# A change to a kernel

A Trainium2 kernel in raw Bass. Each change is traced through the code before it is run; then its result is given, and at the end why.

## The inputs

From the reference program:

~~~python
kernel_name = 'mk_adaln_ffn_d2_seqx_r2_24ee36'
~~~

The reference program's inputs, by name, type and shape:

~~~text
x: float32 [8, 1024, 512]
cond_1024: float32 [8, 512]
L0_cond_W: float32 [512, 1024]
L0_cond_b: float32 [512]
L0_cond_alpha: float32 [512]
L0_ffn_weight_int8: int8 [512, 512]
L0_ffn_weight_scale: float32 [512, 1]
L0_ffn_bias: float32 [512]
L1_cond_weight: float32 [512, 512]
L1_ffn_norm_weight: float32 [512]
L1_ffn_router_w: float32 [8, 512]
L1_ffn_router_b: float32 [8]
L1_ffn_fc1_w: float32 [8, 2048, 512]
L1_ffn_fc1_b: float32 [8, 2048]
L1_ffn_fc2_w: float32 [8, 512, 2048]
L1_ffn_fc2_b: float32 [8, 512]
~~~

## The kernel

This version passes the check below. Parts that the changes do not touch are left out, as marked.

~~~python
import concourse.bass as bass
from concourse import mybir
from contextlib import ExitStack
def adaln_ffn_kernel(nc, x_scan, x_feat, cond_t, wh_t, wz_t, gate_bias, alpha, q_weight_t, q_vecs,
                     mod_w, mod_w_t, norm_w_t, norm_w_row, router_t, router_b, fc1_t, fc1_b,
                     fc2_t, fc2_b, out):
    f32, f16, bf16 = mybir.dt.float32, mybir.dt.float16, mybir.dt.bfloat16
    i32, u32 = mybir.dt.int32, mybir.dt.uint32
    ALU = mybir.AluOpType
    ACT = mybir.ActivationFunctionType
    AX = mybir.AxisListType
    P = 128
    B, S, H = 8, 1024, 512
    K = H // P
    T = B * S
    NT = T // P
    E, FF = 8, 2048
    F = FF // P
    CAP = T // E
    CT = CAP // P
    SB = 16
    NBLK = S // SB
    TT = 512
    SUB = TT // P
    ROUND = 1.5 * 2.0 ** 23
    EXP_ONE = 1 << 23
    BITS = 30
    GATHER = 5
    ABSMAX = bass.bass_isa.ReduceOp.absmax
    def bc(ap, shape):
        return ap.to_broadcast(shape)
    with ExitStack() as ctx:
        def sem(name):
            return ctx.enter_context(nc.semaphore(name))
        ARENA = 53200
        arena = ctx.enter_context(nc.sbuf_tensor("arena", [P, ARENA], f32))
        banks = [ctx.enter_context(nc.psum_tensor(f"bank{n}", [P, 512], f32)) for n in range(8)]
        class Region:
            def __init__(self, at):
                self.at = at
            def take(self, words, dt=f32):
                lo, self.at = self.at, self.at + words
                assert self.at <= ARENA, self.at
                view = arena[:, lo:self.at]
                return view if dt == f32 else view.bitcast(dt)
        keep = Region(0)
        ident = keep.take(P)
        small = keep.take(64)
        ones_f = keep.take(P)
# ... lines 50 to 52 left out
        EXPERTS_AT = keep.at
# ... lines 54 to 64 left out
        AFTER_KEEP = keep.at
        scan = Region(AFTER_KEEP)
        hs = scan.take(B * K * S).rearrange("p (b k t) -> p b k t", b=B, k=K)
        AFTER_HS = scan.at
        wh_hi = scan.take(K * H // 2, f16).rearrange("p (k o) -> p k o", k=K)
        wh_lo = scan.take(K * H // 2, f16).rearrange("p (k o) -> p k o", k=K)
        wz = scan.take(K * H).rearrange("p (k o) -> p k o", k=K)
        xblk = [scan.take(SB * K * B).rearrange("p (t k b) -> p t k b", t=SB, k=K) for _ in range(2)]
        hring = [scan.take(SB * K * B).rearrange("p (t k b) -> p t k b", t=SB, k=K) for _ in range(2)]
        h_hi = scan.take(K * B // 2, f16).rearrange("p (k b) -> p k b", k=K)
        h_lo = scan.take(K * B // 2, f16).rearrange("p (k b) -> p k b", k=K)
        gate = scan.take(K * B)
        gz = scan.take(K * B)
        hv = scan.take(K * B)
        lh = scan.take(K * B)
        leak = scan.take(K * B)
        h0 = scan.take(K * B).rearrange("p (k b) -> p k b", k=K)
        gb_row = scan.take(H)
        hmax = scan.take(NBLK)
        nw_bc = keep_nw
        pro = Region(AFTER_KEEP)
        wh = pro.take(K * H).rearrange("p (k o) -> p k o", k=K)
        mod_sq = pro.take(K * H).rearrange("p (k o) -> p k o", k=K)
        mod_t = pro.take(K * H).rearrange("p (k o) -> p k o", k=K)
        ysq = pro.take(K * B).rearrange("p (k b) -> p k b", k=K)
# ... lines 90 to 153 left out
        xn_rows = nc.dram_tensor("xn_rows", [T, H], f32, kind="Internal").ap()
# ... lines 155 to 160 left out
        xblk_in = [sem(f"xblk_in{p}") for p in range(2)]
        pre_ready = sem("pre_ready")
        gate_ready = sem("gate_ready")
        v_ready = sem("v_ready")
        hi_ready = sem("hi_ready")
        h_ready = sem("h_ready")
        lo_ready = sem("lo_ready")
        lh_ready = sem("lh_ready")
        max_taken = sem("max_taken")
        split_ready = sem("split_ready")
        states_moved = sem("states_moved")
        gz_ready = sem("gz_ready")
        aux_in = sem("aux_in")
        aux_ready = sem("aux_ready")
        aux_done = sem("aux_done")
        aux_root = sem("aux_root")
        aux_free = sem("aux_free")
        hmax_in = sem("hmax_in")
# ... lines 179 to 222 left out
        def chain(ins):
            chain.n += 1
            ins.then_inc(dve_step, 1)
            nc.vector.wait_ge(dve_step, chain.n)
        chain.n = 0
        def pchain(ins):
            pchain.n += 1
            ins.then_inc(pool_step, 1)
            nc.gpsimd.wait_ge(pool_step, pchain.n)
        pchain.n = 0
        sq_ready = sem("sq_ready")
        eps_ready = sem("eps_ready")
        load_turn = sem("load_turn")
        row_turn = sem("row_turn")
        hmax_ready = sem("hmax_ready")
        q_raw = sem("q_raw")
        hi_hot_ready = sem("hi_hot_ready")
        got_ready = sem("got_ready")
        ident_ready = sem("ident_ready")
        d_flat = d_rows.rearrange("p b o -> p (b o)")
        ys_flat = ys.rearrange("p k b -> p (k b)")
        vals_flat = vals.rearrange("p e t v -> p (e t v)")
        w_flat = w_all.rearrange("p e c -> p (e c)")
        idx_flat = idx_all.rearrange("p e c -> p (e c)")
        flags_row = flags.rearrange("p e t -> p (e t)")
        x_feat3 = x_feat.rearrange("p (k t) -> p k t", k=K)
        block = ctx.enter_context(nc.Block())
        EPS_D, EPS_N = 1e-8, 1e-5
        LOADS = 5
        AUX_LOADS = 8
        ACC = banks[0:2]
        TRB = banks[2:4]
        XCB = banks[4:6]
        LGB = banks[6:8]
        @block.sync
        def _(sp):
            for dst, src in ((wh, wh_t), (wz, wz_t), (gb_row[0:1, :], gate_bias), (h0, cond_t),
                             (alpha_sb, alpha)):
                sp.dma_start(dst, src).then_inc(loaded, 16)
            for dst, src in ((mod_sb, mod_w), (mod_t, mod_w_t), (nw_t, norm_w_t), (rt_t, router_t),
                             (qw_words, q_weight_t), (vecs[:, 0:2 * K], q_vecs),
                             (nw_bc, norm_w_row.broadcast_to([P, H])), (rb_sb, router_b.broadcast_to([P, E]))):
                sp.dma_start(dst, src).then_inc(aux_in, 16)
            def load_block(n, par):
                if not (isinstance(n, int) and n < 2):
                    sp.wait_ge(lh_ready, (n - 1) * SB + 1)
                sp.dma_start(xblk[par].rearrange("p t k b -> p (t k b)"),
                             x_scan[:, bass.ds(n * (SB * K * B), SB * K * B)]).then_inc(xblk_in[par], 16)
            load_block(0, 0)
            load_block(1, 1)
            with sp.Fori(1, NBLK // 2) as i:
                for par in range(2):
                    load_block(2 * i + par, par)
            with sp.Fori(0, B) as b:
                for s in range(2 * SUB):
                    u, par = b * (2 * SUB) + s, s % 2
                    sp.wait_ge(orow_ready, u + 1)
                    sp.dma_start(out[bass.ds(u * P, P), :], orow[par]).then_inc(out_stored[par], 16)
                    sp.wait_ge(xn_ready, u + 1)
                    sp.dma_start(xn_rows[bass.ds(u * P, P), :], yrow[par]).then_inc(xn_stored[par], 16)
            sp.wait_ge(idx_ready, E)
            def load_expert(e, par, first=False):
                rows = e * P if isinstance(e, int) else sp.snap(e * P)
                if not isinstance(e, int):
                    sp.wait_ge(mid_ready, (e - 1) * (2 * F))
                    sp.sem_inc(load_turn, 1)
                    sp.wait_ge(y_sum, (e - 1) * CT)
                    sp.sem_inc(load_turn, 1)
                sp.dma_start(fc1_bias[par], fc1_b[bass.ds(rows, P), :]).then_inc(bias_in[par], 16)
                sp.dma_start(fc2_bias[par], fc2_b[bass.ds(e, 1), :].broadcast_to([P, H])).then_inc(bias_in[par], 16)
                if not first:
                    sp.wait_ge(fc1_done, e)
                sp.dma_start(fc1_sb.rearrange("p k f -> p (k f)"), fc1_t[bass.ds(rows, P), :]).then_inc(fc1_in, 16)
                if not first:
                    sp.wait_ge(fc2_done, e)
                sp.dma_start(fc2_sb.rearrange("p f o -> p (f o)"), fc2_t[bass.ds(rows, P), :]).then_inc(fc2_in, 16)
            load_expert(0, 0, first=True)
            load_expert(1, 1)
            with sp.Fori(1, E // 2) as i:
                load_expert(2 * i, 0)
                load_expert(2 * i + 1, 1)
            sp.wait_ge(out_stored[0], 16 * NT // 2)
            sp.wait_ge(out_stored[1], 16 * NT // 2)
            for c in range(4):
                sp.wait_ge(ye_stored[c], 16 * E * CT // 4)
        def pe_block(n, par, more=True):
            pz = banks[par][:, :].rearrange("p (t m b) -> p t m b", t=SB, m=K)
            nxt = banks[1 - par][:, :].rearrange("p (t m b) -> p t m b", t=SB, m=K)
            queue = zw_products(nxt, xblk[1 - par]) if more else []
            for s in range(SB):
                def product(w, h):
                    for m in range(K):
                        for k in range(K):
                            ins = nc.tensor.matmul(pz[:, s, m, :], w[:, k, m * P:(m + 1) * P], h[:, k, :],
                                                   start=False, stop=False, skip_group_check=True)
                    return ins
                nc.tensor.wait_ge(hi_ready, n * SB + s + 1)
                product(wh_hi, h_hi)
                product(wh_lo, h_hi)
                nc.tensor.wait_ge(lo_ready, n * SB + s + 1)
                product(wh_hi, h_lo).then_inc(pre_ready, 1)
                if more and s == 3:
                    nc.tensor.wait_ge(xblk_in[1 - par], zw_in_value(n, par))
                if s >= 3:
                    for _ in range(2):
                        if queue:
                            queue.pop(0)()
        def zw_in_value(n, par):
            if isinstance(n, int):
                return 16 * ((n + 1) // 2 + 1)
            return 8 * (n - par) + 16 * (par + 1)
        def zw_products(bank, x):
            todo = []
            for m in range(K):
                def bias(m=m):
                    nc.tensor.matmul(bank[:, :, m, :], gb_row[0:1, m * P:(m + 1) * P], ones_f[0:1, :],
                                     start=(m == 0), stop=False, skip_group_check=True)
                todo.append(bias)
                for k in range(K):
                    def prod(m=m, k=k):
                        nc.tensor.matmul(bank[:, :, m, :], wz[:, k, m * P:(m + 1) * P], x[:, :, k, :],
                                         start=False, stop=False, skip_group_check=True)
                    todo.append(prod)
            return todo
        def pe_quant(t):
            nc.tensor.wait_ge(q_ready, t + 1)
            for m in range(K):
                if not (isinstance(t, int) and t == 0 and m < 2):
                    nc.tensor.wait_ge(ffn_ready, t * K + m - 1)
                for k in range(K):
                    ins = nc.tensor.matmul(ACC[m % 2][:, :], qw_sb[:, k, m * P:(m + 1) * P], q_sb[:, k, :],
                                           start=(k == 0), stop=(k == K - 1))
                ins.then_inc(acc_ready, 1)
        def pe_tile(b, half, more=True):
            t = b * 2 + half
            if more:
                pe_quant(t + 1)
            nc.tensor.wait_ge(xp_ready, (t + 1) * K)
            nc.tensor.wait_ge(wb_ready, b + 1)
            x = xt[half]
            for s in range(SUB):
                u, par = t * SUB + s, s % 2
                first = isinstance(t, int) and t == 0 and s < 2
                if not first:
                    nc.tensor.wait_ge(y_ready, u - 1)
                for k in range(K):
                    ins = nc.tensor.matmul(XCB[par][:, :], x[:, k, s * P:(s + 1) * P], wb[:, k, :],
                                           start=(k == 0), stop=(k == K - 1))
                ins.then_inc(xc_ready, 1)
                if not first:
                    nc.tensor.wait_ge(lg_used, u - 1)
                for k in range(K):
                    ins = nc.tensor.matmul(LGB[par][:, 0:P], x[:, k, s * P:(s + 1) * P], route_sb[:, k, :],
                                           start=(k == 0), stop=(k == K - 1))
                ins.then_inc(lg_ready, 1)
                if not first:
                    nc.tensor.wait_ge(orow_ready, u - 1)
                for k in range(K):
                    ins = nc.tensor.transpose(TRB[par][:, k * P:(k + 1) * P], x[:, k, s * P:(s + 1) * P], ident)
                ins.then_inc(tr_ready, 1)
        def pe_xe_t(e):
            nc.tensor.wait_ge(xe_in, (e + 1) * (16 * CT))
            for c in range(CT):
                if not (isinstance(e, int) and e == 0 and c < 2):
                    nc.tensor.wait_ge(xtr_moved, e * CT + c - 1)
                for k in range(K):
                    ins = nc.tensor.transpose(banks[c % 2][:, k * P:(k + 1) * P],
                                              xe_row[:, c, k * P:(k + 1) * P], ident)
                ins.then_inc(xtr_ready, 1)
        def pe_expert(e, more=True):
            nc.tensor.wait_ge(fc1_in, (e + 1) * 16)
            nc.tensor.wait_ge(xtr_moved, (e + 1) * CT)
            for f in range(F):
                for half in range(2):
                    j = 2 * f + half
                    if not (isinstance(e, int) and e == 0 and j < 4):
                        nc.tensor.wait_ge(mid_ready, e * (2 * F) + j - 3)
                    for k in range(K):
                        ins = nc.tensor.matmul(banks[4 + j % 4][:, :], fc1_sb[:, k, f * P:(f + 1) * P],
                                               xe_t[:, k, half * 512:(half + 1) * 512],
                                               start=(k == 0), stop=(k == K - 1))
                    ins.then_inc(mid_pre, 1)
            nc.tensor.wait_ge(mid_pre, (e + 1) * (2 * F))
            pe_sem_inc(fc1_done)
            if more:
                pe_xe_t(e + 1)
            nc.tensor.wait_ge(fc2_in, (e + 1) * 16)
            nc.tensor.wait_ge(mid_ready, (e + 1) * (2 * F))
            for c in range(CT):
                if not (isinstance(e, int) and e == 0 and c < 2):
                    nc.tensor.wait_ge(y_sum, e * CT + c - 1)
                for f in range(F):
                    ins = nc.tensor.matmul(banks[2 + c % 2][:, :], mid[:, f, c * P:(c + 1) * P], fc2_sb[:, f, :],
                                           start=(f == 0), stop=(f == F - 1))
                ins.then_inc(y_pre, 1)
            nc.tensor.wait_ge(y_pre, (e + 1) * CT)
            pe_sem_inc(fc2_done)
        def pe_sem_inc(x):
            nc.tensor.sem_inc(x, 1)
        def pe_prefix(n):
            nc.tensor.wait_ge(flag_ready, n + 1)
            nc.tensor.matmul(banks[2][:, :], tri, flags_row, start=True, stop=True)
            nc.tensor.matmul(banks[3][:, :], ones_b, flags_row, start=True, stop=True).then_inc(rank_done, 1)
        @block.tensor
        def _(pe):
            pe.wait_ge(aux_ready, 1)
            for m in range(K):
                for k in range(K):
# ... lines 431 to 434 left out
            for b in range(B):
                if b >= 2:
                    pe.wait_ge(aux_root, b)
                for k in range(K):
                    ins = nc.tensor.matmul(banks[3 + b % 2][:, :], ysq_wide[:, k, b, :], mod_sq[:, k, :],
                                           start=(k == 0), stop=(k == K - 1))
                ins.then_inc(aux_done, 1)
            pe.wait_ge(aux_ready, 2)
            for ic in range(K):
                for k in range(K):
                    ins = nc.tensor.matmul(banks[5][:, ic * B * E:(ic + 1) * B * E],
                                           mod_t[:, k, ic * P:(ic + 1) * P], g_t[:, k, :, :],
                                           start=(ic == 0 and k == 0), stop=(ic == K - 1 and k == K - 1),
                                           skip_group_check=True)
            ins.then_inc(aux_done, 1)
            pe.wait_ge(split_ready, 1)
            pe.wait_ge(xblk_in[0], 16)
            for f in zw_products(banks[0][:, :].rearrange("p (t m b) -> p t m b", t=SB, m=K), xblk[0]):
                f()
            for m in range(K):
                for k in range(K):
                    nc.tensor.matmul(banks[0][:, m * B:(m + 1) * B], wh[:, k, m * P:(m + 1) * P],
                                     h0[:, k, :], start=False, stop=False, skip_group_check=True)
            with pe.Fori(0, NBLK // 2 - 1) as i:
                pe_block(2 * i, 0)
                pe_block(2 * i + 1, 1)
            pe_block(NBLK - 2, 0)
            pe_block(NBLK - 1, 1, more=False)
            pe.wait_ge(gate_ready, S)
            pe.wait_ge(ident_ready, 1)
            pe_quant(0)
            pe_tile(0, 0)
            pe_tile(0, 1)
            with pe.Fori(1, B - 1) as b:
                pe_tile(b, 0)
# ... lines 470 to 472 left out
            with pe.Fori(0, BITS) as i:
                pe.wait_ge(cnt_ready, i + 1)
                nc.tensor.matmul(banks[0][:, 0:E], ones_b, cnt, start=True, stop=True).then_inc(count_done, 1)
            pe.wait_ge(cnt_ready, BITS + 1)
            nc.tensor.matmul(banks[0][:, 0:E], ones_b, cnt, start=True, stop=True).then_inc(count_done, 1)
            pe_prefix(0)
            pe_prefix(1)
            with pe.Fori(0, E // 2) as i:
                for par in range(2):
                    pe.wait_ge(hot_ready, 2 * i + par + 1)
                    for t in range(NT):
                        ins = nc.tensor.matmul(banks[4 + par][:, 0:GATHER * CT], onehot[par][:, t, :],
# ... lines 485 to 487 left out
            pe_expert(0)
            with pe.Fori(1, E - 1) as e:
                pe_expert(e)
            pe_expert(E - 1, more=False)
        def act_block(n, par):
            for s in range(SB):
                pz = banks[par][:, s * K * B:(s + 1) * K * B]
                nc.scalar.wait_ge(pre_ready, n * SB + s + 1)
                nc.scalar.activation(gate, pz, ACT.Sigmoid, scale=small[:, 1:2]).then_inc(gate_ready, 1)
                nc.scalar.wait_ge(v_ready, n * SB + s + 1)
                nc.scalar.activation(h_hi.rearrange("p k b -> p (k b)"), hv, ACT.Tanh).then_inc(hi_ready, 1)
                if s == 0 and not (isinstance(n, int) and n < 2):
                    nc.scalar.wait_ge(states_moved, n - 1)
                    nc.scalar.wait_ge(max_taken, n - 1)
                nc.scalar.activation(hring[par][:, s].rearrange("p k b -> p (k b)"), hv, ACT.Tanh).then_inc(h_ready, 1)
        def act_chunks(t):
            for m in range(K):
                nc.scalar.wait_ge(acc_ready, t * K + m + 1)
                if not (isinstance(t, int) and t == 0 and m < 2):
                    nc.scalar.wait_ge(xp_ready, t * K + m - 1)
                nc.scalar.activation(ffn[m % 2], ACC[m % 2][:, :], ACT.Identity, bias=vecs[:, K + m:K + m + 1],
                                     scale=vecs[:, 2 * K + m:2 * K + m + 1]).then_inc(ffn_ready, 1)
        def act_tile(b, half, more=True):
            t = b * 2 + half
            if more:
                act_chunks(t + 1)
            for s in range(SUB):
# ... lines 515 to 520 left out
                nc.scalar.activation(ss[:, 2 + par:3 + par], ss[:, par:par + 1], ACT.Sqrt, bias=small[:, 11:12],
                                     scale=1.0 / H).then_inc(root_ready, 1)
                nc.scalar.wait_ge(tr_ready, u + 1)
                if not (isinstance(t, int) and t == 0 and s < 2):
                    nc.scalar.wait_ge(out_stored[par], out_value(b, half, s))
                nc.scalar.activation(orow[par], TRB[par][:, :], ACT.Copy).then_inc(orow_ready, 1)
        def out_value(b, half, s):
            return b * (16 * SUB) + 16 * ((half * SUB + s) // 2)
        def bias_value(e, par):
            return (e - par) * 16 + 32
        @block.scalar
        def _(act):
# ... lines 533 to 536 left out
            for b in range(B):
                act.wait_ge(aux_done, b + 2)
                nc.scalar.activation(d_rows[:, b, :], banks[3 + b % 2][:, :], ACT.Sqrt,
                                     bias=small[:, 10:11]).then_inc(aux_root, 1)
            act.wait_ge(split_ready, 1)
            act_block(0, 0)
            act_block(1, 1)
# ... lines 544 to 557 left out
            def mid_half(e, par):
                nc.scalar.wait_ge(bias_in[par], bias_value(e, par))
                for f in range(F):
                    for half in range(2):
                        j = 2 * f + half
                        nc.scalar.wait_ge(mid_pre, e * (2 * F) + j + 1)
                        nc.scalar.activation(mid[:, f, half * 512:(half + 1) * 512], banks[4 + j % 4][:, :],
                                             ACT.Gelu, bias=fc1_bias[par][:, f:f + 1]).then_inc(mid_ready, 1)
            with act.Fori(0, E // 2) as i:
                mid_half(2 * i, 0)
                mid_half(2 * i + 1, 1)
        def dve_block(n, par):
            v = nc.vector
            for s in range(SB):
                xs = xblk[par][:, s].rearrange("p k b -> p (k b)")
                hr = hring[par][:, s].rearrange("p k b -> p (k b)")
                v.wait_ge(gate_ready, n * SB + s + 1)
                if s == 0:
                    v.wait_ge(xblk_in[par], 8 * (n - par) + 16)
                v.tensor_tensor(gz, gate, xs, ALU.mult).then_inc(gz_ready, 1)
                v.wait_ge(gz_ready, n * SB + s + 1)
                v.wait_ge(lh_ready, n * SB + s + 1)
                v.tensor_tensor(hv, gz, lh, ALU.add).then_inc(v_ready, 1)
                v.wait_ge(h_ready, n * SB + s + 1)
                v.tensor_tensor(h_lo.rearrange("p k b -> p (k b)"), hr, h_hi.rearrange("p k b -> p (k b)"),
                                ALU.subtract).then_inc(lo_ready, 1)
                v.tensor_tensor(lh, hr, leak, ALU.mult).then_inc(lh_ready, 1)
            v.tensor_reduce(hmax[:, bass.ds(n, 1)], hring[par].rearrange("p t k b -> p (t k b)"), AX.X, ALU.max,
                            apply_absolute_value=True).then_inc(max_taken, 1)
        def dve_quant(b, half, t):
            v = nc.vector
            hb = hs[:, b, :, half * TT:(half + 1) * TT] if isinstance(b, int) else \
                hs[:, bass.ds(b, 1), :, half * TT:(half + 1) * TT].rearrange("p b k t -> p (b k) t")
            if not (isinstance(t, int) and t == 0):
                v.wait_ge(acc_ready, t * K)
            v.tensor_scalar(hb, hb, vecs[:, 3 * K:3 * K + 1], ROUND, ALU.mult, ALU.add).then_inc(q_raw, 1)
            v.wait_ge(q_raw, t + 1)
            v.tensor_scalar(q_sb, hb, ROUND, 127.0, ALU.subtract, ALU.min).then_inc(q_ready, 1)
        def dve_add(b, half, t):
            v = nc.vector
            v.wait_ge(xt_in[half], b * 16 + 16)
            for m in range(K):
                v.wait_ge(ffn_ready, t * K + m + 1)
                v.tensor_tensor(xt[half][:, m, :], xt[half][:, m, :], ffn[m % 2], ALU.add).then_inc(xp_ready, 1)
        def dve_finish(b, u, par):
            v = nc.vector
            v.wait_ge(root_ready, u + 1)
            v.reciprocal(rstd[:, bass.ds(u, 1)], ss[:, 2 + par:3 + par]).then_inc(rstd_ready, 1)
            v.wait_ge(rstd_ready, u + 1)
            v.scalar_tensor_tensor(yrow[par], yrow[par], rstd[:, bass.ds(u, 1)], nw_bc, ALU.mult,
                                   ALU.mult).then_inc(xn_ready, 1)
            v.wait_ge(lg_ready, u + 1)
            v.tensor_scalar(probs[:, bass.ds(u * E, E)], LGB[par][:, bass.ds(b * E, E)], rstd[:, bass.ds(u, 1)],
                            None, ALU.mult).then_inc(lg_used, 1)
        def dve_tile(b, half, quant=True, add=True):
            v = nc.vector
            t = b * 2 + half
# ... lines 615 to 632 left out
        def drow(b):
            return d_flat[:, bass.ds(b * H, H)]
        def ys_of(k, b):
            return ys_flat[:, bass.ds(b + k * B, 1)]
        def dve_count(c):
            v = nc.vector
        def dve_prefix(n):
            v = nc.vector
            v.wait_ge(rank_done, n + 1)
            chain(v.tensor_copy(tot.rearrange("p e t -> p (e t)"), banks[3][:, :]))
            for e in range(E):
                ins = v.tensor_tensor_scan(cum[:, e, :], ones64, tot[:, e, :], 0.0, ALU.mult, ALU.add)
            chain(ins)
            chain(v.tensor_tensor(cum, cum, tot, ALU.subtract))
            chain(v.tensor_tensor(rank.rearrange("p e t -> p (e t)"), banks[2][:, :],
                                  cum.rearrange("p e t -> p (e t)"), ALU.add))
        @block.vector
        def _(dve):
# ... lines 651 to 684 left out
            chain(v.tensor_reduce(small[:, 3:4], wz, AX.XY, ALU.max, apply_absolute_value=True))
            v.tensor_tensor(small[:, 4:5], small[:, 2:3], small[:, 3:4], ALU.max).then_inc(wmax_in, 1)
            v.wait_ge(wmax_out, 1)
            scale_bits = small[:, 6:7].bitcast(i32)
# ... lines 689 to 693 left out
            v.tensor_scalar(gb_row[0:1, :], gb_row[0:1, :], small[0:1, 0:1], None, ALU.mult)
            chain(v.tensor_scalar(wh, wh, small[:, 0:1], None, ALU.mult))
            chain(v.tensor_copy(wh_hi, wh))
            chain(v.tensor_tensor(wh_lo, wh, wh_hi, ALU.subtract))
            chain(v.tensor_scalar(alpha_sb, alpha_sb, -1.0, 1.0, ALU.mult, ALU.add))
            chain(v.tensor_copy(leak.rearrange("p (k b) -> p k b", k=K), bc(alpha_sb[:, :, None], [P, K, B])))
            chain(v.tensor_tensor(lh, leak, h0.rearrange("p k b -> p (k b)"), ALU.mult))
            v.memset(h_lo, 0.0)
            chain(v.memset(h_hi, 0.0))
            for x in (hi_ready, lo_ready, lh_ready, split_ready):
                dve.sem_inc(x, 1)
            with dve.Fori(0, NBLK // 2) as i:
                dve_block(2 * i, 0)
                dve_block(2 * i + 1, 1)
            v.wait_ge(max_taken, NBLK)
            v.tensor_reduce(small[:, 12:13], hmax, AX.X, ALU.max).then_inc(hmax_in, 1)
            v.wait_ge(hmax_out, 1)
            chain(v.tensor_scalar(small[:, 14:15], small[:, 13:14], 1.0 / 127.0, 1e-5, ALU.mult, ALU.max))
            v.reciprocal(vecs[:, 3 * K:3 * K + 1], small[:, 14:15])
            chain(v.tensor_scalar(vecs[:, 2 * K:3 * K], vecs[:, 0:K], small[:, 14:15], None, ALU.mult))
            dve.sem_inc(hmax_ready, 1)
            v.wait_ge(states_moved, NBLK)
            dve_quant(0, 0, 0)
            dve_add(0, 0, 0)
# ... lines 718 to 729 left out
            chain(v.tensor_reduce(gsum, pr, AX.X, ALU.max))
            v.tensor_tensor(pr, pr, bc(gsum[:, :, None], [P, NT, E]), ALU.subtract).then_inc(logit_ready, 1)
            v.wait_ge(exp_ready, 1)
            chain(v.tensor_reduce(gsum, pr, AX.X, ALU.add))
# ... lines 734 to 738 left out
            def count(flag, n):
                with nc.allow_low_precision(reason="at most 64 flags, which bf16 holds exactly"):
                    nc.vector.tensor_reduce(cnt, flag, AX.X, ALU.add).then_inc(cnt_ready, 1)
                nc.vector.wait_ge(count_done, n + 1)
            STEPS = 6
            base = chain.n
            def link(ins, i, j):
                ins.then_inc(dve_loop, 1)
                nc.vector.wait_ge(dve_loop, i * STEPS + j)
# ... lines 748 to 823 left out
            def move_xe(e):
                for c in range(CT):
                    v.wait_ge(xtr_ready, e * CT + c + 1)
                    v.tensor_copy(xe_t[:, :, c * P:(c + 1) * P],
                                  banks[c % 2][:, :].rearrange("p (k n) -> p k n", k=K)).then_inc(xtr_moved, 1)
            def current(e, par):
                v.tensor_copy(w_cur[par], w_flat[:, bass.ds(e * CT, CT)])
                v.tensor_copy(idx_cur[par], idx_flat[:, bass.ds(e * CT, CT)]).then_inc(cur_ready, 1)
            def finish_expert(e, par, more=True):
                if more:
                    if not (isinstance(e, int) and e == 0):
                        for c in range(4):
                            v.wait_ge(ye_stored[c], e * 32)
                    current(e + 1, 1 - par)
                    move_xe(e + 1)
                v.wait_ge(bias_in[par], bias_value(e, par))
                for c in range(CT):
                    v.wait_ge(y_pre, e * CT + c + 1)
                    if not (isinstance(e, int) and e == 0 and c < 4):
                        v.wait_ge(ye_stored[c % 4], e * 32 + 16 * (c // 4))
                    v.tensor_tensor(ye[c % 4], banks[2 + c % 2][:, :], fc2_bias[par], ALU.add).then_inc(y_sum, 1)
                    v.wait_ge(y_sum, e * CT + c + 1)
                    v.tensor_scalar(ye[c % 4], ye[c % 4], w_cur[par][:, c:c + 1], None, ALU.mult).then_inc(ye_ready, 1)
# ... lines 847 to 850 left out
            finish_expert(1, 1)
            with dve.Fori(1, E // 2 - 1) as i:
                finish_expert(2 * i, 0)
                finish_expert(2 * i + 1, 1)
            finish_expert(E - 2, 0)
            finish_expert(E - 1, 1, more=False)
        def pool_block(n, par):
            g = nc.gpsimd
            g.wait_ge(h_ready, (n + 1) * SB)
            g.tensor_copy(hs[:, :, :, bass.ds(n * SB, SB)],
                          hring[par].rearrange("p t k b -> p b k t")).then_inc(states_moved, 1)
        @block.gpsimd
        def _(pool):
            g = nc.gpsimd
            pchain(g.memset(ident, 0.0))
            g.affine_select(out=ident, in_=ident, compare_op=ALU.not_equal, fill=1.0, base=0,
                            pattern=[[-1, P]], channel_multiplier=1).then_inc(ident_ready, 1)
            g.wait_ge(wmax_in, 1)
            g.partition_all_reduce(small[:, 5:6], small[:, 4:5], P, ABSMAX).then_inc(wmax_out, 1)
            g.wait_ge(split_ready, 1)
            with pool.Fori(0, NBLK // 2) as i:
                pool_block(2 * i, 0)
                pool_block(2 * i + 1, 1)
            g.wait_ge(hmax_in, 1)
            g.partition_all_reduce(small[:, 13:14], small[:, 12:13], P, ABSMAX).then_inc(hmax_out, 1)
            def load_x(b, half):
                t = b * 2 + half
                g.dma_start(xt[half], x_feat3[:, :, bass.ds(t * TT, TT)]).then_inc(xt_in[half], 16)
            g.wait_ge(hmax_out, 1)
            load_x(0, 0)
# ... lines 881 to 896 left out
            g.wait_ge(iota_ready, 5)
            g.sem_inc(iota_ready, 1)
            def gather(e, par):
                g.wait_ge(cur_ready, e + 1)
                if not (isinstance(e, int) and e == 0):
                    g.wait_ge(xtr_ready, e * CT)
                g.sem_inc(row_turn, 1)
                for c in range(CT):
                    g.indirect_dma_start(xe_row[:, c, :], None, xn_rows[:, :],
                                         bass.IndirectOffsetOnAxis(idx_cur[par][:, c:c + 1].bitcast(u32), 0)
                                         ).then_inc(xe_in, 16)
            def scatter(e, par):
                if not (isinstance(e, int) and e == 0):
                    for c in range(4):
                        g.wait_ge(ye_stored[c], e * 32)
                for c in range(CT):
                    g.wait_ge(ye_ready, e * CT + c + 1)
                    g.sem_inc(row_turn, 1)
                    g.indirect_dma_start(out[:, :],
                                         bass.IndirectOffsetOnAxis(idx_cur[par][:, c:c + 1].bitcast(u32), 0),
                                         ye[c % 4], None, compute_op=ALU.add).then_inc(ye_stored[c % 4], 16)
            for par in range(2):
                g.wait_ge(xn_stored[par], 16 * NT // 2)
                g.wait_ge(out_stored[par], 16 * NT // 2)
# ... lines 921 to 929 left out
def kernel(x, cond_1024, L0_cond_W, L0_cond_b, L0_cond_alpha, L0_ffn_weight_int8, L0_ffn_weight_scale,
# ... lines 931 to 936 left out
    B, S, H = x.shape
    P = 128
    K = H // P
    E, FF, _ = L1_ffn_fc1_w.shape
    x, W = np.asarray(x), np.asarray(L0_cond_W)
    def by_part(m):
        m = np.asarray(m)
        n = m.shape[1]
        return np.ascontiguousarray(m.reshape(-1, P, n).transpose(1, 0, 2).reshape(P, -1))
    def cols(v):
        return np.ascontiguousarray(np.asarray(v).reshape(-1, P).T)
    def row(v):
        return np.ascontiguousarray(np.asarray(v).reshape(1, -1))
    fc1 = np.asarray(L1_ffn_fc1_w).reshape(E, FF, K, P).transpose(0, 3, 2, 1).reshape(E * P, K * FF)
    fc2 = np.asarray(L1_ffn_fc2_w).reshape(E, H, FF // P, P).transpose(0, 3, 2, 1).reshape(E * P, FF // P * H)
    arrays = {
        "x_scan": x.reshape(B, S, K, P).transpose(3, 1, 2, 0).reshape(P, S * K * B),
        "x_feat": x.reshape(B * S, K, P).transpose(2, 1, 0).reshape(P, K * B * S),
        "cond_t": by_part(np.asarray(cond_1024).T),
        "wh_t": by_part(W[:, :H].T),
        "wz_t": by_part(W[:, H:].T),
        "gate_bias": row(L0_cond_b),
        "alpha": cols(L0_cond_alpha),
# ... lines 960 to 974 left out
    aps = [nc.dram_tensor(f"{n}_dram", a.shape, _mybir.dt.from_np(a.dtype), kind="ExternalInput").ap()
           for n, a in arrays.items()]
    out = nc.dram_tensor("out_dram", (B * S, H), _mybir.dt.float32, kind="ExternalOutput").ap()
# ... lines 978 to 981 left out
~~~

## The check

Each version is built for the chip and then run in the instruction-level simulator with its race detector on. The run must end, and the outputs must be finite and agree with the reference within bounds. A version can fail by a data race, a semaphore race, a deadlock, NaN or inf, wrong values, a read of memory that it has not written, or a refusal by the build. The simulator fills memory that was never written with NaN and refuses most reads of bytes that still belong to an earlier tile.

## Change 1, to the kernel above

~~~diff
--- before.py
+++ after.py
@@ -69,18 +69,17 @@
         wh_hi = scan.take(K * H // 2, f16).rearrange("p (k o) -> p k o", k=K)
         wh_lo = scan.take(K * H // 2, f16).rearrange("p (k o) -> p k o", k=K)
         wz = scan.take(K * H).rearrange("p (k o) -> p k o", k=K)
-        xblk = [scan.take(SB * K * B).rearrange("p (t k b) -> p t k b", t=SB, k=K) for _ in range(2)]
+        xblk = [scan.take(SB * K * B).rearrange("p (k t b) -> p k t b", k=K, t=SB) for _ in range(2)]
+        zl = [scan.take(SB * K * B * 2).rearrange("p (t c w) -> p t c w", t=SB, w=2) for _ in range(2)]
         hring = [scan.take(SB * K * B).rearrange("p (t k b) -> p t k b", t=SB, k=K) for _ in range(2)]
         h_hi = scan.take(K * B // 2, f16).rearrange("p (k b) -> p k b", k=K)
         h_lo = scan.take(K * B // 2, f16).rearrange("p (k b) -> p k b", k=K)
-        gate = scan.take(K * B)
-        gz = scan.take(K * B)
-        hv = scan.take(K * B)
-        lh = scan.take(K * B)
+        gate = scan.take(K * B * 2).rearrange("p (c w) -> p c w", w=2)
+        hv = scan.take(K * B * 2).rearrange("p (c w) -> p c w", w=2)
         leak = scan.take(K * B)
         h0 = scan.take(K * B).rearrange("p (k b) -> p k b", k=K)
         gb_row = scan.take(H)
-        hmax = scan.take(NBLK)
+        hmax = scan.take(2 * NBLK)
         nw_bc = keep_nw
         pro = Region(AFTER_KEEP)
         wh = pro.take(K * H).rearrange("p (k o) -> p k o", k=K)
@@ -169,7 +168,7 @@
         max_taken = sem("max_taken")
         split_ready = sem("split_ready")
         states_moved = sem("states_moved")
-        gz_ready = sem("gz_ready")
+        zl_ready = sem("zl_ready")
         aux_in = sem("aux_in")
         aux_ready = sem("aux_ready")
         aux_done = sem("aux_done")
@@ -233,12 +232,15 @@
         sq_ready = sem("sq_ready")
         eps_ready = sem("eps_ready")
         load_turn = sem("load_turn")
-        row_turn = sem("row_turn")
+        pool_turn = sem("pool_turn")
         hmax_ready = sem("hmax_ready")
         q_raw = sem("q_raw")
         hi_hot_ready = sem("hi_hot_ready")
         got_ready = sem("got_ready")
         ident_ready = sem("ident_ready")
+        h_hi_flat = h_hi.rearrange("p k b -> p (k b)")
+        h_lo_flat = h_lo.rearrange("p k b -> p (k b)")
+        hring_flat = [h.rearrange("p t k b -> p t (k b)") for h in hring]
         d_flat = d_rows.rearrange("p b o -> p (b o)")
         ys_flat = ys.rearrange("p k b -> p (k b)")
         vals_flat = vals.rearrange("p e t v -> p (e t v)")
@@ -247,6 +249,14 @@
         flags_row = flags.rearrange("p e t -> p (e t)")
         x_feat3 = x_feat.rearrange("p (k t) -> p k t", k=K)
         block = ctx.enter_context(nc.Block())
+        HALF = (range(0, K // 2), range(K // 2, K))
+        HC = K * B // 2
+        STEP2 = 2 * SB
+        def sums(par, m, at, n):
+            at += (m % 2) * SB * B
+            return banks[2 * par + m // 2][:, at:at + n]
+        def pre(par, j, s):
+            return banks[2 * par + j][:, 0:2 * SB * B].rearrange("p (m t b) -> p m t b", m=2, t=SB)[:, :, s, :]
         EPS_D, EPS_N = 1e-8, 1e-5
         LOADS = 5
         AUX_LOADS = 8
@@ -265,8 +275,9 @@
                 sp.dma_start(dst, src).then_inc(aux_in, 16)
             def load_block(n, par):
                 if not (isinstance(n, int) and n < 2):
-                    sp.wait_ge(lh_ready, (n - 1) * SB + 1)
-                sp.dma_start(xblk[par].rearrange("p t k b -> p (t k b)"),
+                    sp.wait_ge(zl_ready, n - 1)
+                    sp.wait_ge(gate_ready, (n - 2) * STEP2 + 1)
+                sp.dma_start(xblk[par].rearrange("p k t b -> p (k t b)"),
                              x_scan[:, bass.ds(n * (SB * K * B), SB * K * B)]).then_inc(xblk_in[par], 16)
             load_block(0, 0)
             load_block(1, 1)
@@ -306,21 +317,31 @@
             for c in range(4):
                 sp.wait_ge(ye_stored[c], 16 * E * CT // 4)
         def pe_block(n, par, more=True):
-            pz = banks[par][:, :].rearrange("p (t m b) -> p t m b", t=SB, m=K)
-            nxt = banks[1 - par][:, :].rearrange("p (t m b) -> p t m b", t=SB, m=K)
-            queue = zw_products(nxt, xblk[1 - par]) if more else []
+            queue = zw_products(1 - par, xblk[1 - par]) if more else []
             for s in range(SB):
-                def product(w, h):
-                    for m in range(K):
-                        for k in range(K):
-                            ins = nc.tensor.matmul(pz[:, s, m, :], w[:, k, m * P:(m + 1) * P], h[:, k, :],
+                def product(w, h, ms, ks):
+                    for m in ms:
+                        for k in ks:
+                            ins = nc.tensor.matmul(sums(par, m, s * B, B), w[:, k, m * P:(m + 1) * P], h[:, k, :],
                                                    start=False, stop=False, skip_group_check=True)
                     return ins
-                nc.tensor.wait_ge(hi_ready, n * SB + s + 1)
-                product(wh_hi, h_hi)
-                product(wh_lo, h_hi)
-                nc.tensor.wait_ge(lo_ready, n * SB + s + 1)
-                product(wh_hi, h_lo).then_inc(pre_ready, 1)
+                at = n * STEP2 + 2 * s
+                nc.tensor.wait_ge(hi_ready, at + 1)
+                product(wh_hi, h_hi, HALF[0], HALF[0])
+                product(wh_lo, h_hi, HALF[0], HALF[0])
+                product(wh_hi, h_hi, HALF[1], HALF[0])
+                product(wh_lo, h_hi, HALF[1], HALF[0])
+                nc.tensor.wait_ge(lo_ready, at + 1)
+                product(wh_hi, h_lo, HALF[0], HALF[0])
+                nc.tensor.wait_ge(hi_ready, at + 2)
+                product(wh_hi, h_hi, HALF[0], HALF[1])
+                product(wh_lo, h_hi, HALF[0], HALF[1])
+                nc.tensor.wait_ge(lo_ready, at + 2)
+                product(wh_hi, h_lo, HALF[0], HALF[1]).then_inc(pre_ready, 1)
+                product(wh_hi, h_lo, HALF[1], HALF[0])
+                product(wh_hi, h_hi, HALF[1], HALF[1])
+                product(wh_lo, h_hi, HALF[1], HALF[1])
+                product(wh_hi, h_lo, HALF[1], HALF[1]).then_inc(pre_ready, 1)
                 if more and s == 3:
                     nc.tensor.wait_ge(xblk_in[1 - par], zw_in_value(n, par))
                 if s >= 3:
@@ -331,16 +352,17 @@
             if isinstance(n, int):
                 return 16 * ((n + 1) // 2 + 1)
             return 8 * (n - par) + 16 * (par + 1)
-        def zw_products(bank, x):
+        def zw_products(par, x):
             todo = []
             for m in range(K):
                 def bias(m=m):
-                    nc.tensor.matmul(bank[:, :, m, :], gb_row[0:1, m * P:(m + 1) * P], ones_f[0:1, :],
-                                     start=(m == 0), stop=False, skip_group_check=True)
+                    nc.tensor.matmul(sums(par, m, 0, SB * B), gb_row[0:1, m * P:(m + 1) * P], ones_f[0:1, :],
+                                     start=(m % 2 == 0), stop=False, skip_group_check=True)
                 todo.append(bias)
                 for k in range(K):
                     def prod(m=m, k=k):
-                        nc.tensor.matmul(bank[:, :, m, :], wz[:, k, m * P:(m + 1) * P], x[:, :, k, :],
+                        nc.tensor.matmul(sums(par, m, 0, SB * B), wz[:, k, m * P:(m + 1) * P],
+                                         x[:, k, :, :].rearrange("p t b -> p (t b)"),
                                          start=False, stop=False, skip_group_check=True)
                     todo.append(prod)
             return todo
@@ -449,18 +471,18 @@
             ins.then_inc(aux_done, 1)
             pe.wait_ge(split_ready, 1)
             pe.wait_ge(xblk_in[0], 16)
-            for f in zw_products(banks[0][:, :].rearrange("p (t m b) -> p t m b", t=SB, m=K), xblk[0]):
+            for f in zw_products(0, xblk[0]):
                 f()
             for m in range(K):
                 for k in range(K):
-                    nc.tensor.matmul(banks[0][:, m * B:(m + 1) * B], wh[:, k, m * P:(m + 1) * P],
+                    nc.tensor.matmul(sums(0, m, 0, B), wh[:, k, m * P:(m + 1) * P],
                                      h0[:, k, :], start=False, stop=False, skip_group_check=True)
             with pe.Fori(0, NBLK // 2 - 1) as i:
                 pe_block(2 * i, 0)
                 pe_block(2 * i + 1, 1)
             pe_block(NBLK - 2, 0)
             pe_block(NBLK - 1, 1, more=False)
-            pe.wait_ge(gate_ready, S)
+            pe.wait_ge(gate_ready, 2 * S)
             pe.wait_ge(ident_ready, 1)
             pe_quant(0)
             pe_tile(0, 0)
@@ -491,15 +513,21 @@
             pe_expert(E - 1, more=False)
         def act_block(n, par):
             for s in range(SB):
-                pz = banks[par][:, s * K * B:(s + 1) * K * B]
-                nc.scalar.wait_ge(pre_ready, n * SB + s + 1)
-                nc.scalar.activation(gate, pz, ACT.Sigmoid, scale=small[:, 1:2]).then_inc(gate_ready, 1)
-                nc.scalar.wait_ge(v_ready, n * SB + s + 1)
-                nc.scalar.activation(h_hi.rearrange("p k b -> p (k b)"), hv, ACT.Tanh).then_inc(hi_ready, 1)
-                if s == 0 and not (isinstance(n, int) and n < 2):
-                    nc.scalar.wait_ge(states_moved, n - 1)
-                    nc.scalar.wait_ge(max_taken, n - 1)
-                nc.scalar.activation(hring[par][:, s].rearrange("p k b -> p (k b)"), hv, ACT.Tanh).then_inc(h_ready, 1)
+                at = n * STEP2 + 2 * s
+                for j in range(2):
+                    nc.scalar.wait_ge(pre_ready, at + j + 1)
+                    nc.scalar.activation(gate[:, j * HC:(j + 1) * HC, 1].rearrange("p (k b) -> p k b", b=B),
+                                         pre(par, j, s), ACT.Sigmoid,
+                                         scale=small[:, 1:2]).then_inc(gate_ready, 1)
+                for j in range(2):
+                    v = hv[:, j * HC:(j + 1) * HC, 1]
+                    nc.scalar.wait_ge(v_ready, at + j + 1)
+                    nc.scalar.activation(h_hi_flat[:, j * HC:(j + 1) * HC], v, ACT.Tanh).then_inc(hi_ready, 1)
+                    if s == 0 and j == 0 and not (isinstance(n, int) and n < 2):
+                        nc.scalar.wait_ge(states_moved, n - 1)
+                        nc.scalar.wait_ge(max_taken, 2 * (n - 1))
+                    nc.scalar.activation(hring_flat[par][:, s, j * HC:(j + 1) * HC], v,
+                                         ACT.Tanh).then_inc(h_ready, 1)
         def act_chunks(t):
             for m in range(K):
                 nc.scalar.wait_ge(acc_ready, t * K + m + 1)
@@ -569,21 +597,29 @@
         def dve_block(n, par):
             v = nc.vector
             for s in range(SB):
-                xs = xblk[par][:, s].rearrange("p k b -> p (k b)")
-                hr = hring[par][:, s].rearrange("p k b -> p (k b)")
-                v.wait_ge(gate_ready, n * SB + s + 1)
+                at = n * STEP2 + 2 * s
                 if s == 0:
-                    v.wait_ge(xblk_in[par], 8 * (n - par) + 16)
-                v.tensor_tensor(gz, gate, xs, ALU.mult).then_inc(gz_ready, 1)
-                v.wait_ge(gz_ready, n * SB + s + 1)
-                v.wait_ge(lh_ready, n * SB + s + 1)
-                v.tensor_tensor(hv, gz, lh, ALU.add).then_inc(v_ready, 1)
-                v.wait_ge(h_ready, n * SB + s + 1)
-                v.tensor_tensor(h_lo.rearrange("p k b -> p (k b)"), hr, h_hi.rearrange("p k b -> p (k b)"),
-                                ALU.subtract).then_inc(lo_ready, 1)
-                v.tensor_tensor(lh, hr, leak, ALU.mult).then_inc(lh_ready, 1)
-            v.tensor_reduce(hmax[:, bass.ds(n, 1)], hring[par].rearrange("p t k b -> p (t k b)"), AX.X, ALU.max,
-                            apply_absolute_value=True).then_inc(max_taken, 1)
+                    v.wait_ge(zl_ready, n + 1)
+                for j in range(2):
+                    c = slice(j * HC, (j + 1) * HC)
+                    v.wait_ge(gate_ready, at + j + 1)
+                    v.wait_ge(lh_ready, at + j + 1)
+                    v.tensor_tensor_scan(hv[:, c, :].rearrange("p c w -> p (c w)"),
+                                         gate[:, c, :].rearrange("p c w -> p (c w)"),
+                                         zl[par][:, s, c, :].rearrange("p c w -> p (c w)"), 0.0,
+                                         ALU.mult, ALU.add).then_inc(v_ready, 1)
+                for j in range(2):
+                    c = slice(j * HC, (j + 1) * HC)
+                    hr = hring_flat[par][:, s, c]
+                    v.wait_ge(h_ready, at + j + 1)
+                    v.tensor_tensor(h_lo_flat[:, c], hr, h_hi_flat[:, c], ALU.subtract).then_inc(lo_ready, 1)
+                    nxt = zl[par][:, s + 1, c, 1] if s < SB - 1 else zl[1 - par][:, 0, c, 1]
+                    v.tensor_tensor(nxt, hr, leak[:, c], ALU.mult).then_inc(lh_ready, 1)
+                if s % (SB // 2) == SB // 2 - 1:
+                    q = s // (SB // 2)
+                    v.tensor_reduce(hmax[:, bass.ds(2 * n + q, 1)],
+                                    hring_flat[par][:, q * (SB // 2):(q + 1) * (SB // 2), :], AX.XY, ALU.max,
+                                    apply_absolute_value=True).then_inc(max_taken, 1)
         def dve_quant(b, half, t):
             v = nc.vector
             hb = hs[:, b, :, half * TT:(half + 1) * TT] if isinstance(b, int) else \
@@ -697,15 +733,17 @@
             chain(v.tensor_tensor(wh_lo, wh, wh_hi, ALU.subtract))
             chain(v.tensor_scalar(alpha_sb, alpha_sb, -1.0, 1.0, ALU.mult, ALU.add))
             chain(v.tensor_copy(leak.rearrange("p (k b) -> p k b", k=K), bc(alpha_sb[:, :, None], [P, K, B])))
-            chain(v.tensor_tensor(lh, leak, h0.rearrange("p k b -> p (k b)"), ALU.mult))
+            chain(v.tensor_tensor(zl[0][:, 0, :, 1], leak, h0.rearrange("p k b -> p (k b)"), ALU.mult))
+            chain(v.memset(gate, 0.0))
             v.memset(h_lo, 0.0)
             chain(v.memset(h_hi, 0.0))
-            for x in (hi_ready, lo_ready, lh_ready, split_ready):
-                dve.sem_inc(x, 1)
+            for x in (hi_ready, lo_ready, lh_ready):
+                dve.sem_inc(x, 2)
+            dve.sem_inc(split_ready, 1)
             with dve.Fori(0, NBLK // 2) as i:
                 dve_block(2 * i, 0)
                 dve_block(2 * i + 1, 1)
-            v.wait_ge(max_taken, NBLK)
+            v.wait_ge(max_taken, 2 * NBLK)
             v.tensor_reduce(small[:, 12:13], hmax, AX.X, ALU.max).then_inc(hmax_in, 1)
             v.wait_ge(hmax_out, 1)
             chain(v.tensor_scalar(small[:, 14:15], small[:, 13:14], 1.0 / 127.0, 1e-5, ALU.mult, ALU.max))
@@ -854,9 +892,17 @@
                 finish_expert(2 * i + 1, 1)
             finish_expert(E - 2, 0)
             finish_expert(E - 1, 1, more=False)
+        def pool_spread(n, par):
+            g = nc.gpsimd
+            g.wait_ge(xblk_in[par], 16 * (n // 2 + 1) if isinstance(n, int) else 8 * (n - par) + 16)
+            if not (isinstance(n, int) and n < 2):
+                g.wait_ge(v_ready, (n - 1) * STEP2)
+            g.sem_inc(pool_turn, 1)
+            g.tensor_copy(zl[par][:, :, :, 0].rearrange("p t (k b) -> p t k b", k=K),
+                          xblk[par].rearrange("p k t b -> p t k b")).then_inc(zl_ready, 1)
         def pool_block(n, par):
             g = nc.gpsimd
-            g.wait_ge(h_ready, (n + 1) * SB)
+            g.wait_ge(h_ready, (n + 1) * STEP2)
             g.tensor_copy(hs[:, :, :, bass.ds(n * SB, SB)],
                           hring[par].rearrange("p t k b -> p b k t")).then_inc(states_moved, 1)
         @block.gpsimd
@@ -868,9 +914,14 @@
             g.wait_ge(wmax_in, 1)
             g.partition_all_reduce(small[:, 5:6], small[:, 4:5], P, ABSMAX).then_inc(wmax_out, 1)
             g.wait_ge(split_ready, 1)
-            with pool.Fori(0, NBLK // 2) as i:
-                pool_block(2 * i, 0)
-                pool_block(2 * i + 1, 1)
+            pool_spread(0, 0)
+            pool_spread(1, 1)
+            with pool.Fori(0, NBLK // 2 - 1) as i:
+                for par in range(2):
+                    pool_block(2 * i + par, par)
+                    pool_spread(2 * i + 2 + par, par)
+            pool_block(NBLK - 2, 0)
+            pool_block(NBLK - 1, 1)
             g.wait_ge(hmax_in, 1)
             g.partition_all_reduce(small[:, 13:14], small[:, 12:13], P, ABSMAX).then_inc(hmax_out, 1)
             def load_x(b, half):
@@ -900,7 +951,7 @@
                 g.wait_ge(cur_ready, e + 1)
                 if not (isinstance(e, int) and e == 0):
                     g.wait_ge(xtr_ready, e * CT)
-                g.sem_inc(row_turn, 1)
+                g.sem_inc(pool_turn, 1)
                 for c in range(CT):
                     g.indirect_dma_start(xe_row[:, c, :], None, xn_rows[:, :],
                                          bass.IndirectOffsetOnAxis(idx_cur[par][:, c:c + 1].bitcast(u32), 0)
@@ -911,7 +962,7 @@
                         g.wait_ge(ye_stored[c], e * 32)
                 for c in range(CT):
                     g.wait_ge(ye_ready, e * CT + c + 1)
-                    g.sem_inc(row_turn, 1)
+                    g.sem_inc(pool_turn, 1)
                     g.indirect_dma_start(out[:, :],
                                          bass.IndirectOffsetOnAxis(idx_cur[par][:, c:c + 1].bitcast(u32), 0),
                                          ye[c % 4], None, compute_op=ALU.add).then_inc(ye_stored[c % 4], 16)
@@ -950,7 +1001,7 @@
     fc1 = np.asarray(L1_ffn_fc1_w).reshape(E, FF, K, P).transpose(0, 3, 2, 1).reshape(E * P, K * FF)
     fc2 = np.asarray(L1_ffn_fc2_w).reshape(E, H, FF // P, P).transpose(0, 3, 2, 1).reshape(E * P, FF // P * H)
     arrays = {
-        "x_scan": x.reshape(B, S, K, P).transpose(3, 1, 2, 0).reshape(P, S * K * B),
+        "x_scan": x.reshape(B, S // 16, 16, K, P).transpose(4, 1, 3, 2, 0).reshape(P, S * K * B),
         "x_feat": x.reshape(B * S, K, P).transpose(2, 1, 0).reshape(P, K * B * S),
         "cond_t": by_part(np.asarray(cond_1024).T),
         "wh_t": by_part(W[:, :H].T),
~~~

### Trace

1. Hunks in order, without judgement.
- Buffers: `xblk` becomes (k t b). `zl` is new, two of [P,16,32,2]. `gate` and `hv` become [P,32,2]. `gz` and `lh` go. `hmax` doubles to 128 columns.
- Semaphores: `gz_ready` becomes `zl_ready`; `row_turn` becomes `pool_turn`.
- Helpers: `HALF`, `HC`=16, `STEP2`=32, `sums`, `pre`, flat views. A block uses PSUM banks 2·par and 2·par+1.
- SP `load_block`: waits on `zl_ready` and `gate_ready`.
- PE: products split by halves, two `pre_ready` per step; `zw_products`, the h0 products and the final `gate_ready` wait are re-indexed.
- ACT: two sigmoids, then two pairs of tanh per step.
- DVE: a scan replaces multiply and add; the leak product goes into `zl`; two maxima per block; starting values change.
- Pool: `pool_spread` is added, and the loop is peeled.
- Host: `x_scan` is re-ordered.

2. Space. `zl` adds 2048 words, `hmax` adds 64, and `gate`, `gz`, `hv`, `lh` cancel (128 before, 128 after). Growth is 2112 words. The scan region after keep is now 41824 words of 53200, leaving 11376 for keep. Keep's full size and the later regions are left out, so the total cannot be formed.

3. Layout of x. The host gives (P, 64, K, 16, B). Block n starts at n·512 and holds (k t b), as `xblk` reads it. The moving operand `x[:, k, :, :]` is 128 contiguous words, and the output `sums(par, m, 0, 128)` has 128 columns. The shapes agree.

4. PSUM layout. For par 0, m=0 takes bank 0 columns 0:128, m=1 bank 0 128:256, m=2 and m=3 the same in bank 1. `pre(par, j, s)` selects [P,2,8], strides 128 and 1, starting at s·8; `sums(par, m, s*B, B)` writes exactly these. The gate slice splits into [P,2,8] in the same (k b) order.

5. Does the start flag wipe a neighbour? `start=(m % 2 == 0)` fires once per bank, on its first bias. The Trainium skill says the first matmul clears bits over the whole 2 KiB bank and that a later one overwrites where bits are clear. So m=1's bias overwrites fresh columns, and later products add. The queue has 20 entries and 13 steps pop two each: 26 places suffice.

6. Bank sharing between PE and ACT. After `pre_ready` at+1 PE writes only bank 2·par+1 while ACT reads bank 2·par. At step s+1 PE first waits `hi_ready` at+3. The initial increment is 2, so value at+3 comes from step s's tanh j=0, which ACT issues after both sigmoids. ACT is a strict FIFO, so both banks have been read. The zw entries go to the other pair, last read by ACT in the previous block. No collision here.

7. Older uses of banks 2 and 3. ACT's Sqrt reads banks 3 and 4 before `act_block(0, 0)`. PE reaches zw for banks 2 and 3 at s=3 of block 0, after tanh results that follow those Sqrts on ACT. Lines 431 to 434 are left out, so their bank is unknown. After the scan, `pe.wait_ge(gate_ready, 2 * S)` covers the final reads before banks 0 to 3 are reused.

8. Completeness of the halves. For m in half 0 six products precede the first increment: hi·hi, lo·hi, hi·lo for each k half. For half 1 the same six precede the second. Each k half of `h_hi` or `h_lo` is read after its own count. Could ACT overwrite `h_hi` while PE still reads half 1? The tanh follows sigmoid j=1, which waits `pre_ready` at+2, PE's last product of the step. `h_lo` is written only after the `h_ready` of the `hring` tanh, which ACT issues after that tanh. Both closed.

9. Scan arithmetic. Per pair: w=0 has gate 0, so state = 0·old + x; w=1 gives gate·x + leak·h. The gate's w=0 words come from `chain(v.memset(gate, 0.0))` before `split_ready`; ACT writes only w=1. The argument order matches the existing scan in `dve_prefix`. Each half starts from 0.0 and all states are finite, so 0·old is 0. `hv[..., 1]` is what ACT reads.

10. Who fills `zl`? w=0 for all t comes from `pool_spread`, and DVE waits `zl_ready` n+1. w=1 of slot 0 in block 0 comes from the starting product; slot s+1 comes from step s, and slot 15 feeds `zl[1 - par][:, 0, c, 1]`. `lh_ready` starts at 2; step s, half j of block n needs 32n+2s+j+1, reached by the previous step's same half. Every read is preceded by its write.

11. Reuse of `zl`. Spread n waits `v_ready` (n-1)·32, the end of block n-2's scans: 32 for n=2, 1984 for n=63. It may overlap block n-1's final leak write into `zl[par]`, slot 0. Those are w=1 words against w=0 words, four bytes each and disjoint, so no byte is shared. That is a pair unordered by semaphores, but not a conflict.

12. Reuse of `xblk`. Load n=2 waits `zl_ready`≥1 (spread 0 done) and `gate_ready`≥1. The latter follows block 0's `pre_ready`, hence its zw matmuls, which precede it on PE. Load 63 waits 62 and 1953, naming spread 61 and block 61. Spread waits `xblk_in` 16 for n=0 or 1, 32 for n=2 or 3, 512 for n=62 or 63. Only one load per parity is in flight.

13. Is there a cycle? Pool runs spread 0, 1, block 0, spread 2, block 1, spread 3. Block n's scan needs spread n, which needs the end of block n-2 and load n; load n needs spread n-2 and block n-2's first gate. PE's zw for block n waits on load n during block n-1. The last trip i=30 does block 60, spread 62, block 61, spread 63, then the peeled blocks 62 and 63. No cycle.

14. `hring` and maxima. Block n waits `states_moved` n-1 and `max_taken` 2(n-1), block n-2's two maxima. The reduction at s=7 and s=15 follows both `h_ready` waits. Column 2n+q ends at 127; the final wait is 128. `pool_block` waits (n+1)·32.

15. Operands. The Pool copy is [P,16,4,8] in SBUF on both sides, with no PSUM. GpSimd's shared port with VectorE costs time only. The scan is SBUF with all operands at partition 0. `load_block` now has two register waits before a DMA with no `sem_inc` between, unlike `load_expert`; DVE and ACT already stack such waits, but the Trainium skill does not say whether SP's DMA may. This stays a small open risk.

16. Old names. Printed uses of `gz`, `lh`, and `row_turn` are all replaced; left-out lines are not visible.

17. Weighing. No fault follows from the printed lines. The riskiest new access is the spread into `zl` beside DVE, closed by `g.wait_ge(v_ready, (n - 1) * STEP2)` and the disjoint w words. Residual doubts are the space total, the interleaved words and the double wait. The forecast is a pass.

Verdict before the run: it passes the check (chance of passing: 75 in 100).

### Result

The version passed the check.

## Why change 1 passed

A near version failed with a data race:

~~~text
PsumBankConflict: PSUM bank conflict (core 0): Activation READ(bank0) and the earlier PE WRITE(bank0) both use PSUM bank 0, partitions 0-31, and nothing orders them: the earlier instruction is PE instruction #148 and engine Activation is only synchronized with PE instructions through #132.
Prior Instruction I-471 :  PE Matmult out=[dt.float32@bank0_set+384:[[512, 128], [1, 8]]] in=[dt.float16@arena_set+100648:[[106400, 128], [1, 8]], dt.float16@arena_set+86128:[[106400, 128], [1, 128]]] start_tensor_calc=False stop_tensor_calc=False tile_size=(128, 128) tile_position=(0, 0)  update:S[pre_ready]++1
[cut]
~~~

From that version to this one (the hunks that bear on the fault; one other is left out):

~~~diff
--- before.py
+++ after.py
@@ -253,4 +253,9 @@
         HC = K * B // 2
         STEP2 = 2 * SB
+        def sums(par, m, at, n):
+            at += (m % 2) * SB * B
+            return banks[2 * par + m // 2][:, at:at + n]
+        def pre(par, j, s):
+            return banks[2 * par + j][:, 0:2 * SB * B].rearrange("p (m t b) -> p m t b", m=2, t=SB)[:, :, s, :]
         EPS_D, EPS_N = 1e-8, 1e-5
         LOADS = 5
@@ -313,11 +318,10 @@
                 sp.wait_ge(ye_stored[c], 16 * E * CT // 4)
         def pe_block(n, par, more=True):
-            pz = banks[par][:, :].rearrange("p (m t b) -> p m t b", m=K, t=SB)
-            queue = zw_products(banks[1 - par], xblk[1 - par]) if more else []
+            queue = zw_products(1 - par, xblk[1 - par]) if more else []
             for s in range(SB):
                 def product(w, h, ms, ks):
                     for m in ms:
                         for k in ks:
-                            ins = nc.tensor.matmul(pz[:, m, s, :], w[:, k, m * P:(m + 1) * P], h[:, k, :],
+                            ins = nc.tensor.matmul(sums(par, m, s * B, B), w[:, k, m * P:(m + 1) * P], h[:, k, :],
                                                    start=False, stop=False, skip_group_check=True)
                     return ins
@@ -349,15 +353,14 @@
                 return 16 * ((n + 1) // 2 + 1)
             return 8 * (n - par) + 16 * (par + 1)
-        def zw_products(bank, x):
+        def zw_products(par, x):
             todo = []
             for m in range(K):
-                sums = bank[:, m * SB * B:(m + 1) * SB * B]
-                def bias(m=m, sums=sums):
-                    nc.tensor.matmul(sums, gb_row[0:1, m * P:(m + 1) * P], ones_f[0:1, :],
-                                     start=(m == 0), stop=False, skip_group_check=True)
+                def bias(m=m):
+                    nc.tensor.matmul(sums(par, m, 0, SB * B), gb_row[0:1, m * P:(m + 1) * P], ones_f[0:1, :],
+                                     start=(m % 2 == 0), stop=False, skip_group_check=True)
                 todo.append(bias)
                 for k in range(K):
-                    def prod(m=m, k=k, sums=sums):
-                        nc.tensor.matmul(sums, wz[:, k, m * P:(m + 1) * P],
+                    def prod(m=m, k=k):
+                        nc.tensor.matmul(sums(par, m, 0, SB * B), wz[:, k, m * P:(m + 1) * P],
                                          x[:, k, :, :].rearrange("p t b -> p (t b)"),
                                          start=False, stop=False, skip_group_check=True)
@@ -511,10 +514,9 @@
         def act_block(n, par):
             for s in range(SB):
-                pz = banks[par][:, :].rearrange("p (m t b) -> p m t b", m=K, t=SB)
                 at = n * STEP2 + 2 * s
                 for j in range(2):
                     nc.scalar.wait_ge(pre_ready, at + j + 1)
                     nc.scalar.activation(gate[:, j * HC:(j + 1) * HC, 1].rearrange("p (k b) -> p k b", b=B),
-                                         pz[:, j * 2:j * 2 + 2, s, :], ACT.Sigmoid,
+                                         pre(par, j, s), ACT.Sigmoid,
                                          scale=small[:, 1:2]).then_inc(gate_ready, 1)
                 for j in range(2):
~~~

The likeliest break was PE writing half 1 of a step while ACT already reads half 0. PE signals `pre_ready` for half 0, then issues four more products with `HALF[1]` as outputs. `return banks[2 * par + m // 2][:, at:at + n]` sends m=2, 3 to the second bank of the pair, while `pre(par, j, s)` reads only bank `2 * par + j`, so the first sigmoid and those matmuls never share a bank. On the next step PE waits `hi_ready` at+3, given by a tanh that ACT issues after both sigmoids.

The near version kept all four m in one bank through `pz[:, m, s, :]`. Its message fits: the write at `bank0_set+384` is m=3 (3·128), s=0, and it carries `pre_ready`. Activation was synchronized only through PE #132; #148 is 16 matmuls later, exactly the four half-1 products of four matmuls each. The message does not name the reader, but it must be the j=0 sigmoid of that step: it waits only for the half-0 `pre_ready`, while the j=1 sigmoid waits for the `pre_ready` that #148 itself carries.

The rule comes from the Trainium skill's PSUM page, and the message agrees: two engines on one bank and quadrant collide even at disjoint columns. With two banks, `start=(m % 2 == 0)` starts each bank once. A chip was not run.

The trace in hindsight. The forecast was right. Step 6 decided it: after the first `pre_ready` PE writes only the second bank, and the next step's writes wait for a tanh behind both sigmoids. Step 5 closed the start flag.

Recounted: scan region 41824 words, 20 queue entries against 26 places, six products per half, waits 1984 and 1953 for n=63, 128 maxima.

Steps 2, 7 and 16 touched left-out lines and said so. The pass settles, for this build and simulator, the open space total, the interleaved words of step 11 and the doubled SP wait of step 15; it does not settle them for a chip.

To carry over. When a change splits a PSUM result so that another engine reads one half while PE still writes the other in the same quadrant, check that the halves lie in different banks, not just different columns, and that each bank gets its own start flag.
